# A change to a kernel

A Trainium2 kernel in raw Bass. Each change is traced through the code before it is run; then its result is given, and at the end why.

## The inputs

From the reference program:

~~~python
kernel_name = 'mk_seq_postln_d1_jaxref_r8_39c5bf'
~~~

The reference program's inputs, by name, type and shape:

~~~text
L0_attn_x: float32 [16, 256, 128]
L0_attn_Wg: float32 [128, 128]
L0_attn_bg: float32 [128]
L0_attn_Wv: float32 [128, 128]
L0_attn_bv: float32 [128]
L0_attn_Wo: float32 [128, 128]
L0_attn_bo: float32 [128]
L0_ffn_w_gate: float32 [352, 128]
L0_ffn_w_up: float32 [352, 128]
L0_ffn_w_down: float32 [128, 352]
~~~

## The kernel

This version passes the check below. Parts that the changes do not touch are left out, as marked.

~~~python
from contextlib import ExitStack
import concourse.bass as bass
from concourse import mybir
F32 = mybir.dt.float32
BF16 = mybir.dt.bfloat16
F16 = mybir.dt.float16
I32 = mybir.dt.int32
ALU = mybir.AluOpType
ACT = mybir.ActivationFunctionType
AX = mybir.AxisListType
P = 128
B, T, D = 16, 256, 128
NT = T // P
H = 16
HD = D // H
I = 352
# ... lines 17 to 21 left out
OW = HD + 1
VP = 32
HP = 3 * P
GROUPS = H // 4
GVR, YR, PR = 5, 4, 3
SCW = 384
ROUND = 1.5 * 2.0 ** 22
MASKED = -60000.0
# ... lines 30 to 51 left out
def before(step, b, hd=None):
# ... lines 53 to 61 left out
def layer(nc, x, x_turned, wgvT, WoT, bg, bv, bo, w_gate, w_up, w_down, out):
    with ExitStack() as ctx:
        def sb(name, shape, dt=F32):
            return ctx.enter_context(nc.sbuf_tensor(name, shape, dt))
# ... lines 66 to 68 left out
            return ctx.enter_context(nc.semaphore(name))
        identf = sb("identf", [P, P])
        ident16 = sb("ident16", [P, P], F16)
        onesf = sb("onesf", [P, P])
# ... lines 73 to 79 stand in the diff
        bgrow = sb("bgrow", [1, D])
        bias = sb("bias", [P, 2 * D])
        biasr = sb("biasr", [P, 2 * D])
        biasp = sb("biasp", [P, 2 * D], BF16)
        bias16 = sb("bias16", [P, 2 * D], BF16)
        borow = sb("borow", [1, D])
        bvcol = sb("bvcol", [P, 1])
        bvrep = sb("bvrep", [P, P])
        bgb, cvec = bias[:, 0:D], bias[:, D:2 * D]
        WQ = 6 * P + I
        wf = sb("wf", [P, WQ])
# ... lines 91 to 96 left out
        wdT = sb("wdT", [P, 3, D])
        x_res = sb("x_res", [P, 2, NT, D])
        xT = sb("xT", [P, 2, T])
        gv = sb("gv", [P, GVR, NT, 2 * H, VP])
# ... lines 101 to 108 left out
        Bf = sb("Bf", [P, NT * H, HD])
        B16 = sb("B16", [P, NT * H, 4, HD], F16)
        gw = sb("gw", [P, NT * H, HD])
# ... lines 112 to 123 stand in the diff
        y = sb("y", [P, NT, D])
        y1 = sb("y1", [P, YR, NT, D])
        st1 = sb("st1", [P, NT, 6])
        mv1 = sb("mv1", [P, NT, 2])
# ... lines 128 to 157 left out
        S = ps("S", [P, 3, 512])
        OT = ps("OT", [P, 512])
        WA = ps("WA", [P, 512])
        WB = ps("WB", [P, 512])
        WC = ps("WC", [P, 512])
        WD = ps("WD", [P, 512])
        WB16 = WB[:, :].bitcast(F16)
        ld_w = sem("ld_w")
        ld_b = sem("ld_b")
        ld_f = sem("ld_f")
        ld_x = [sem("ld_x0"), sem("ld_x1")]
        ld_r = [sem("ld_r0"), sem("ld_r1")]
        st_o = [sem("st_o0"), sem("st_o1")]
        c_pool = sem("c_pool")
        c_dve = sem("c_dve")
        s_setup = sem("s_setup")
        c_pe = sem("c_pe")
        s_gv = sem("s_gv")
        s_gvc = sem("s_gvc")
# ... lines 177 to 183 left out
        s_fit = sem("s_fit")
        s_sum = sem("s_sum")
# ... lines 186 to 190 left out
        s_BT = sem("s_BT")
# ... lines 192 to 194 left out
        s_ot = sem("s_ot")
        s_ob = sem("s_ob")
        s_on = sem("s_on")
        s_attn = sem("s_attn")
# ... lines 199 to 201 left out
        s_ln1 = sem("s_ln1")
# ... lines 203 to 276 left out
        def live(x):
            return 0 <= x < B
        def b3(ap, q=QB):
            return ap.rearrange("p (b q) -> p b q", q=q)
        def bc(ap, n):
            return ap.rearrange("p (b a) -> p b a", a=1).to_broadcast([P, ap.shape[-1], n])
        def after_last(eng, *uses):
            for x, s_read, n in uses:
                if live(x):
                    eng.wait_ge(s_read, n)
# ... lines 287 to 303 stand in the diff
                sp.dma_start(v[0:I - 2 * P, 2, :], w[2 * P:I]).then_inc(ld_f, 16)
            sp.dma_start(wf[:, 6 * P:WQ], w_down).then_inc(ld_f, 16)
            for t in range(FIRST, LAST + 2):
                if live(t + 3) and t + 3 >= 2:
                    need(sp, s_gv, t + 2)
                    sp.dma_start(xT[:, (t + 3) % 2, :], x_turned[t + 3]).then_inc(ld_x[(t + 3) % 2], 16)
                if live(t):
                    need(sp, s_ln1, 5 * (t - 2) + 1)
                    sp.dma_start(x_res[:, t % 2], xv[t]).then_inc(ld_r[t % 2], 16)
                if live(t - 5):
                    sp.wait_ge(s_yo, NT * (t - 5) + NT)
                    sp.dma_start(ov[t - 5], yo[:, (t - 5) % 2]).then_inc(st_o[(t - 5) % 2], 16)
            for k in range(2):
                sp.wait_ge(st_o[k], 16 * B // 2)
            with sp.If(flag_set(sp)):
                with sp.Fori(0, B) as b:
                    sp.wait_ge(r_step, before("x^T psum", b))
                    settle(sp)
                    sp.dma_start(r_x[:, :, :], xv[b]).then_inc(r_load, 16)
                    sp.wait_ge(r_step, before("out 1", b) + 1)
                    settle(sp)
                    sp.dma_start(ov[b], r_y1[:, :, :]).then_inc(r_store, 16)
                    sp.wait_ge(r_store, 16 * (b + 1))
# ... lines 327 to 371 stand in the diff
                pool.wait_ge(s_n2, 3 * x + 3)
                sd = seed[:, :].bitcast(F32)
                for k in steps:
                    src = sd if k == 0 else y0
# ... lines 376 to 379 left out
                    pool.tensor_tensor(nt0[:, :], src, src, ALU.mult).then_inc(s_rn, 1)
# ... lines 381 to 384 left out
                    pool.tensor_scalar(nt0[:, :], nt0[:, :], -0.5, 1.5, ALU.mult, ALU.add).then_inc(s_rn, 1)
                    pool.wait_ge(s_rn, 12 * x + 4 * k + 3)
                    pool.tensor_tensor(y0, nt0[:, :], src, ALU.mult).then_inc(s_rn, 1)
# ... lines 388 to 396 left out
            def h_times_scale(x, k):
                pool.wait_ge(s_hr, 4 * (NT * x + k) + 4)
                need(pool, s_hqT, NT * (x - 1) + k + 1)
                pool.tensor_tensor(b3(hq[:, k, 0:I]), b3(hm[:, k]), bc(hs[:, k], QB), ALU.mult).then_inc(s_hq, 1)
            def rstd(x, mv, ve, r, nm, nb, s_in, n_in, s_out):
                pool.wait_ge(s_in, n_in)
                settle(pool)
                pool.tensor_scalar(ve[:, :], mv[:, :, 1], 1.0, LN_EPS, ALU.mult, ALU.add).then_inc(s_out, 1)
                pool.tensor_scalar(nm[:, :], mv[:, :, 0], -1.0, 1.0, ALU.mult, ALU.mult).then_inc(s_out, 1)
                pool.wait_ge(s_out, 4 * x + 1)
                pool.tensor_tensor(r[:, :], ve[:, :], mhalf[:, 0:NT], ALU.pow).then_inc(s_out, 1)
                pool.wait_ge(s_out, 4 * x + 3)
                pool.tensor_tensor(nb[:, :], nm[:, :], r[:, :], ALU.mult).then_inc(s_out, 1)
            for t in range(FIRST, LAST + 1):
                if live(t + 2):
                    newton(t + 2, (0, 1))
                if live(t - 2):
# ... lines 414 to 423 stand in the diff
                    h_over_scale(t - 3, 0)
                if live(t + 2):
# ... lines 426 to 431 stand in the diff
                if live(t - 4):
                    rstd(t - 4, mv2, ve2, rstd2, nm2, nb2, s_ln2, 5 * (t - 4) + 5, s_rs2)
                if live(t - 3):
                    h_times_scale(t - 3, 1)
            with pool.If(flag_set(pool)):
                pool.memset(half4[:, :], 0.5).then_inc(r_ready, 1)
                with pool.Fori(0, B) as b:
# ... lines 439 to 441 left out
                    for n in ("", "2"):
                        pool.wait_ge(r_step, before("var%s + eps" % n, b))
                        settle(pool)
                        pool.tensor_scalar(r_ve[:, :], r_mv[:, :, 1], 1.0, LN_EPS, ALU.mult,
                                           ALU.add).then_inc(r_step, 1)
                        pool.wait_ge(r_step, before("rstd" + n, b))
                        settle(pool)
                        pool.tensor_tensor(r_rstd[:, :], r_ve[:, :], mhalf[:, 0:NT], ALU.pow).then_inc(r_step, 1)
        @block.scalar
        def _(act):
            def exps(x, p):
# ... lines 453 to 455 left out
                need(act, s_pv, group - PR + 1)
                for k in range(2):
                    hd = 2 * p + k
                    act.wait_ge(s_sc, H * x + hd + 1)
                    act.activation(Pm[:, group % PR, hd % 4, :], S[:, (H * x + hd) % 3, 0:SCW],
                                   ACT.Exp, scale=1.0 / ZS).then_inc(s_exp, 1)
            def ln_apply(yy, r, nb, dst, s_done):
                for k in range(NT):
                    act.activation(dst[:, k, :], yy[:, k, :], ACT.Identity, bias=nb[:, k:k + 1],
                                   scale=r[:, k:k + 1]).then_inc(s_done, 1)
# ... lines 466 to 472 stand in the diff
                act.activation(th[:, k, :], WC[:, 0:I], ACT.Tanh, scale=0.5).then_inc(s_th, 1)
            for t in range(FIRST, LAST + 1):
                exps(t, 0)
# ... lines 476 to 486 left out
                if live(t + 1):
                    act.wait_ge(s_A, t + 2)
                    need(act, s_sc, H * t)
                    act.activation(AT[:, (t + 1) % 2].rearrange("p c t -> p (c t)"), WB16, ACT.Copy).then_inc(s_AT, 1)
                exps(t, 3)
                if live(t - 4):
                    for k, bank in enumerate((WC, WD)):
                        act.wait_ge(s_hqT, NT * (t - 4) + k + 1)
                        need(act, s_dn, t - 4)
                        act.activation(hqT[:, k, :], bank[:, 0:HP], ACT.Copy).then_inc(s_hqTc, 1)
                exps(t, 4)
                if live(t + 1):
                    act.wait_ge(s_B, t + 2)
                    act.activation(BT[:, (t + 1) % 2].rearrange("p c t -> p (c t)"), WB16, ACT.Copy).then_inc(s_BT, 1)
# ... lines 501 to 503 left out
                if live(t - 1) or live(t - 2):
# ... lines 505 to 511 left out
                    act.activation(xaT[:, c0:c1], WC[:, c0:c1], ACT.Copy).then_inc(s_xac, 1)
                exps(t, 6)
                if live(t + 3):
                    x = t + 3
                    act.wait_ge(s_gv, x + 1)
# ... lines 517 to 522 left out
                    act.activation(gv[:, x % GVR, :, :, 0:HD].rearrange("p n h d -> p (n h) d"),
                                   WA[:, :].rearrange("p (q d) -> p q d", d=HD), ACT.Copy).then_inc(s_gvc, 1)
# ... lines 525 to 531 left out
            with act.If(flag_set(act)):
                with act.Fori(0, B) as b:
                    with act.Fori(0, H) as hd:
                        for k, (q0, q1) in enumerate(((0, P), (P, SCW))):
                            act.wait_ge(r_step, before("exp %d" % k, b, hd))
                            settle(act)
                            act.activation(r_p[:, q0:q1], r_c[:, q0:q1], ACT.Exp,
                                           scale=r_fit[:, k:k + 1]).then_inc(r_step, 1)
                    for k in range(NT):
                        act.wait_ge(r_step, before("tanh %d" % k, b))
                        settle(act)
# ... lines 543 to 566 stand in the diff
                if p == 0:
                    pe.wait_ge(s_AT, x + 1)
                    pe.wait_ge(s_BT, x + 1)
                need(pe, s_exp, H * x + 2 * p - 1)
                pair = [(2 * p + k, (H * x + 2 * p + k) % 3) for k in range(2)]
                for hd, bank in pair:
                    pe.matmul(S[:, bank, 0:SCW], ident16[:, :], mask16[:, :], start=True, stop=False)
                for kt, (q0, q1) in enumerate(((0, T), (T, SCW))):
                    for hd, bank in pair:
                        r, c = 32 * (hd % 4), hd // 4
                        i = pe.matmul(S[:, bank, q0:q1], AT[r:r + 32, x % 2, c, kt * P:(kt + 1) * P],
                                      BT[r:r + 32, x % 2, c, T - (q1 - q0):T], start=False, stop=(kt == 1))
                        if kt == 1:
                            i.then_inc(s_sc, 1)
# ... lines 581 to 587 stand in the diff
                if c % 2 == 0:
# ... lines 589 to 608 stand in the diff
                pe.matmul(WC[:, 0:I], lhs, wguT[:, 0:I], start=True, stop=True)
                pe.matmul(WD[:, 0:I], lhs, wguT[:, I:2 * I], start=True, stop=True).then_inc(s_gu, 1)
            def turn16(src, s_done):
                for c in range(4):
                    for n in range(NT):
                        i = pe.transpose(WB16[:, c * T + n * P:c * T + (n + 1) * P], src[:, n * H + 4 * c:n * H + 4 * c + 4].rearrange("p h r d -> p (h r d)"),
# ... lines 615 to 632 stand in the diff
                    after_last(pe, (t - 3, s_h, NT * (t - 3) + 2))
                    for k, bank in enumerate((WC, WD)):
                        pe.wait_ge(s_hq, NT * (t - 4) + k + 1)
                        for n in range(3):
                            i = pe.transpose(bank[:, n * P:(n + 1) * P], hq[:, k, n * P:(n + 1) * P], identf[:, :])
# ... lines 638 to 640 left out
                    pe.wait_ge(s_AT, t + 2)
                    pe.wait_ge(s_Blo, t + 2)
                    turn16(B16, s_B)
# ... lines 644 to 649 stand in the diff
                    for k in range(NT):
                        for n, (k0, kn) in enumerate(KC):
                            i = pe.matmul(WD[:, k * D:(k + 1) * D], hqT[0:kn, k, n * P:(n + 1) * P], wdT[0:kn, n, :],
# ... lines 653 to 657 left out
                if live(t - 1):
                    after_last(pe, *wc_last)
                    pe.wait_ge(s_attn, t)
                    for k in range(NT):
                        i = pe.transpose(WC[:, k * P:(k + 1) * P],
                                         attn[:, k * H:(k + 1) * H, :].rearrange("p h d -> p (h d)"), identf[:, :])
                    i.then_inc(s_aT, 1)
                if live(t - 2):
                    after_last(pe, *wc_last)
                    pe.wait_ge(s_xq, 9 * (t - 2) + 9)
                    for k in range(NT):
# ... lines 669 to 685 stand in the diff
                            i = pe.matmul(WB[:, qt * D:(qt + 1) * D], win16[:, blk * P:(blk + 1) * P],
                                          A16[:, kt * H:(kt + 1) * H, r, :], start=(n == 0), stop=(n == len(todo) - 1))
                    i.then_inc(s_win, 1)
# ... lines 689 to 709 stand in the diff
                        pe.matmul(WB[:, k * D:(k + 1) * D], xaT[:, k * P:(k + 1) * P], woT[:, :],
                                  start=(k == 0), stop=False)
                    pe.matmul(WB[:, 0:T].rearrange("p (n d) -> p n d", n=NT), ones16[:, :],
                              bias16[:, D:2 * D].rearrange("p (a d) -> p a d", a=1).to_broadcast([P, NT, D]),
# ... lines 714 to 716 left out
            pe.matmul(WC[:, 0:1], onesf[:, :], ok[:, 0:1], start=True, stop=True).then_inc(s_oksum, 1)
            def turn_back(dst, src, rows=P):
# ... lines 719 to 721 left out
            with pe.If(flag_set(pe)):
                with pe.Fori(0, B) as b:
# ... lines 724 to 727 left out
                    turn_back(WA, lambda n: r_x[:, n, :]).then_inc(r_step, 1)
                    pe.wait_ge(r_step, before("gv psum", b))
# ... lines 730 to 764 left out
                    turn_back(WA, lambda n: r_attn[:, n, :]).then_inc(r_step, 1)
# ... lines 766 to 773 left out
                    turn_back(WA, lambda n: r_n4[:, n * D:(n + 1) * D]).then_inc(r_step, 1)
# ... lines 775 to 782 left out
                    for k, bank in enumerate((WA, WB)):
                        for c, (k0, kn) in enumerate(KC):
                            i = pe.transpose(bank[0:kn, c * P:(c + 1) * P],
                                             r_n4[:, k * I + k0:k * I + k0 + kn], identf[:, :])
# ... lines 787 to 789 left out
                    for k in range(NT):
                        for c, (k0, kn) in enumerate(KC):
                            i = pe.matmul(WC[:, k * D:(k + 1) * D], r_hT[0:kn, k, c, :], wdT[0:kn, c, :],
                                          start=c == 0, stop=c == 2)
# ... lines 794 to 804 stand in the diff
                    .then_inc(c_dve, 1)
                dve.wait_ge(c_dve, 3)
                dve.tensor_scalar(wq_s[:, :], wq_max[:, :], 1.0 / 6.0, 1e-12, ALU.mult, ALU.max).then_inc(c_dve, 1)
                dve.wait_ge(c_dve, 4)
                dve.tensor_scalar(wq_max[:, :], wq_s[:, :], NUDGE, None, ALU.mult).then_inc(c_dve, 1)
                dve.wait_ge(c_dve, 5)
                dve.reciprocal(wq_r[:, :], wq_max[:, :]).then_inc(c_dve, 1)
                dve.wait_ge(c_dve, 6)
                dve.tensor_tensor(b3(wf[:, :]), b3(wf[:, :]), bc(wq_r[:, :], QB), ALU.mult).then_inc(c_dve, 1)
            def weights_exponent():
                dve.wait_ge(c_dve, 7)
                dve.tensor_scalar(wq_u[:, :].bitcast(I32), wf[:, :].bitcast(I32), 0x7F800000, None,
                                  ALU.bitwise_and).then_inc(c_dve, 1)
                dve.wait_ge(c_dve, 8)
                dve.tensor_scalar(wq_u[:, :], wq_u[:, :], 1.0, ROUND, ALU.max, ALU.mult).then_inc(c_dve, 1)
            def weights_round():
                dve.wait_ge(c_dve, 9)
                dve.tensor_tensor(wq_m[:, :], wf[:, :], wq_u[:, :], ALU.add).then_inc(c_dve, 1)
            def weights_grid():
                dve.wait_ge(c_dve, 10)
                dve.tensor_tensor(wq_m[:, :], wq_m[:, :], wq_u[:, :], ALU.subtract).then_inc(s_setup, 1)
# ... lines 826 to 838 stand in the diff
                if step == 0:
                    dve.wait_ge(s_gsq, x + 1)
                    dve.tensor_reduce(n2[:, x, :], gsq[:, :, :], AX.X, ALU.add).then_inc(s_n2, 1)
# ... lines 842 to 845 left out
                else:
                    dve.tensor_scalar(seed[:, :], seed[:, :], -1.0, float(0x5F3759DF), ALU.mult,
                                      ALU.add).then_inc(s_n2, 1)
            def sizes_in_range():
# ... lines 850 to 856 left out
                dve.tensor_reduce(ok[:, 0:1], ok[:, :], AX.X, ALU.min).then_inc(s_okmin, 1)
# ... lines 858 to 861 left out
            def ln_aggr(x, s, st, mv):
                dve.wait_ge(s, 5 * x + 3)
                settle(dve)
                for k in range(NT):
                    dve.bn_aggr(mv[:, k, :], st[:, k, :]).then_inc(s, 1)
            def gate(x, k):
                dve.wait_ge(s_th, NT * x + k + 1)
                need(dve, s_h, NT * x + k)
                dve.scalar_tensor_tensor(out=hh[:, :], in0=th[:, k, :], scalar=1.0, in1=WC[:, 0:I],
                                         op0=ALU.add, op1=ALU.mult).then_inc(s_hh, 1)
            def up(x, k):
                dve.wait_ge(s_hh, NT * x + k + 1)
                need(dve, s_hn, NT * (x - 1) + k + 1)
                dve.tensor_tensor(h[:, k, :], hh[:, :], WD[:, 0:I], ALU.mult).then_inc(s_h, 1)
            def round_h(x, k, step):
# ... lines 877 to 885 left out
                elif step == 2:
                    need(dve, s_hq, NT * (x - 1) + k + 1)
                    dve.tensor_tensor(hm[:, k], hn[:, k], hu[:, k], ALU.add).then_inc(s_hr, 1)
                else:
                    dve.tensor_tensor(hm[:, k], hm[:, k], hu[:, k], ALU.subtract).then_inc(s_hr, 1)
            def h_scale(x, step):
# ... lines 892 to 900 left out
                else:
                    need(dve, s_hrn, x)
                    dve.reciprocal(hr[:, :], hs[:, :, :].rearrange("p n b -> p (n b)")).then_inc(s_hs, 1)
# ... lines 904 to 930 left out
            for t in range(FIRST, LAST + 1):
                if live(t - 2):
                    dve.wait_ge(s_wo, t - 1)
                    dve.wait_ge(ld_r[t % 2], 16 * ((t - 2) // 2 + 1))
                    need(dve, s_y1, NT * (t - 2))
# ... lines 936 to 966 stand in the diff
                    dve.wait_ge(s_Bhi, t + 2)
                    need(dve, s_B, t + 1)
                    dve.tensor_tensor(B16[:, :, 1:4:2, :], twice(Bf), B16[:, :, 0:3:2, :], ALU.subtract).then_inc(s_Blo, 1)
                if live(t - 3):
                    h_scale(t - 3, 1)
                if live(t + 2):
                    dve.wait_ge(s_rn, 12 * (t + 2) + 12)
                    dve.wait_ge(s_gvc, t + 3)
# ... lines 975 to 984 left out
                if live(t - 1):
                    dve.wait_ge(s_ob, t)
                    o = WA[:, 0:NT * H * OW].rearrange("p (q e) -> p q e", e=OW)
                    dve.reciprocal(orec[:, :], o[:, :, HD]).then_inc(s_on, 1)
                if live(t - 2):
                    quant_x(t - 2, 3)
                if live(t - 1):
                    dve.wait_ge(s_on, t)
                    need(dve, s_aT, t - 1)
                    dve.tensor_tensor(attn[:, :, :], o[:, :, 0:HD], bc(orec[:, :], HD), ALU.mult).then_inc(s_attn, 1)
# ... lines 995 to 997 left out
                if live(t + 2):
                    dve.wait_ge(s_Ahi, t + 3)
                    need(dve, s_A, t + 2)
                    dve.tensor_tensor(A16[:, :, 2:4, :], twice(gh), A16[:, :, 0:2, :], ALU.subtract).then_inc(s_Alo, 1)
                if live(t - 2):
# ... lines 1003 to 1010 stand in the diff
                    round_h(t - 3, 0, 2)
                if live(t - 4):
                    dve.wait_ge(s_dn, t - 3)
                    need(dve, s_yo, NT * (t - 4))
                    dve.tensor_tensor(y2[:, :, :], y1[:, (t - 4) % YR],
                                      WD[:, 0:T].rearrange("p (n d) -> p n d", n=NT), ALU.add).then_inc(s_ln2, 1)
# ... lines 1017 to 1019 left out
                    ln_sums(t - 4, s_ln2, y2, st2)
                if live(t - 3):
                    round_h(t - 3, 1, 0)
# ... lines 1023 to 1029 stand in the diff
                if live(t - 3):
                    round_h(t - 3, 1, 1)
                if live(t + 2):
                    dve.wait_ge(s_fit, n + 1)
                    dve.tensor_reduce(rs[:, :], gw[:, :, :], AX.X, ALU.add).then_inc(s_fit, 1)
                if live(t - 3):
                    round_h(t - 3, 1, 2)
                if live(t + 2):
                    dve.wait_ge(s_fit, n + 2)
                    dve.tensor_scalar(den[:, :], rs[:, :], 0.5 / T, 1.0, ALU.mult, ALU.add).then_inc(s_fit, 1)
                if live(t - 3):
                    round_h(t - 3, 1, 3)
# ... lines 1042 to 1049 stand in the diff
                    gene_size(t + 3, 0)
                if live(t - 2):
                    up(t - 2, 0)
# ... lines 1053 to 1062 stand in the diff
            dve.tensor_scalar(flag[:, :], WC[0:1, 0:1], P - 0.5, None, ALU.is_lt).then_inc(s_flag, 1)
            def quantise(b, name, src, n):
                nb = n // QB
                small = 1e-12 if name == "x" else 2e-12
# ... lines 1067 to 1070 left out
                dve.tensor_reduce(mx, b3(src), AX.X, ALU.max, apply_absolute_value=True).then_inc(r_step, 1)
# ... lines 1072 to 1079 left out
                dve.reciprocal(rec, mx).then_inc(r_step, 1)
                dve.wait_ge(r_step, before(name + "/scale", b))
                settle(dve)
                dve.tensor_tensor(b3(val), b3(src), bc(rec, QB), ALU.mult).then_inc(r_step, 1)
# ... lines 1084 to 1092 left out
                dve.tensor_tensor(val, val, u, ALU.add).then_inc(r_step, 1)
                dve.wait_ge(r_step, before(name + " grid", b))
                settle(dve)
                dve.tensor_tensor(val, val, u, ALU.subtract).then_inc(r_step, 1)
# ... lines 1097 to 1099 left out
            def layer_norm(b, n, dst):
# ... lines 1101 to 1108 left out
                for k in range(NT):
                    dve.wait_ge(r_step, before(("out %d" if n else "y1 %d") % k, b))
                    settle(dve)
                    dve.tensor_scalar(dst[:, k, :], r_y[:, k, :], r_mv[:, k, 0:1], r_rstd[:, k:k + 1],
                                      ALU.subtract, ALU.mult).then_inc(r_step, 1)
            def general_head(b, hd):
# ... lines 1115 to 1126 left out
                dve.tensor_copy(r_geneT[:, :], WA[0:HD, 0:T]).then_inc(r_step, 1)
# ... lines 1128 to 1132 left out
                dve.tensor_scalar(r_q[:, :], WA[:, 0:SCW], 1.0, 1e-8, ALU.mult, ALU.add).then_inc(r_step, 1)
                dve.wait_ge(r_step, before("1/norms", b, hd))
                settle(dve)
                dve.reciprocal(r_q[:, :], r_q[:, :]).then_inc(r_step, 1)
                dve.wait_ge(r_step, before("corr", b, hd))
                settle(dve)
                dve.tensor_tensor(r_c[:, :], WC[:, 0:SCW], r_q[:, :], ALU.mult).then_inc(r_step, 1)
# ... lines 1140 to 1155 left out
                for k, (q0, q1) in enumerate(((0, P), (P, SCW))):
                    dve.wait_ge(r_step, before("row sum %d" % k, b, hd))
                    settle(dve)
                    dve.tensor_reduce(r_sum[:, k:k + 1], r_c[:, q0:q1], AX.X, ALU.add).then_inc(r_step, 1)
                dve.wait_ge(r_step, before("denom", b, hd))
                settle(dve)
                dve.tensor_scalar(r_den[:, :], r_sum[:, :], 0.5 / T, 1.0, ALU.mult, ALU.add).then_inc(r_step, 1)
                dve.wait_ge(r_step, before("1/denom", b, hd))
                settle(dve)
                dve.reciprocal(r_rden[:, :], r_den[:, :]).then_inc(r_step, 1)
# ... lines 1166 to 1171 left out
                dve.reciprocal(r_fit[:, :], r_uden[:, :]).then_inc(r_step, 1)
                dve.wait_ge(r_step, before("weighted", b, hd))
                settle(dve)
                dve.tensor_scalar(r_c[:, :], r_c[:, :], 0.5, 0.5, ALU.mult, ALU.add).then_inc(r_step, 1)
# ... lines 1176 to 1178 left out
                for k, (q0, q1) in enumerate(((0, P), (P, SCW))):
                    dve.wait_ge(r_step, before("exp sum %d" % k, b, hd))
                    settle(dve)
                    dve.tensor_reduce(r_sum[:, k:k + 1], r_p[:, q0:q1], AX.X, ALU.add).then_inc(r_step, 1)
                dve.wait_ge(r_step, before("1/exp sum", b, hd))
                settle(dve)
                dve.reciprocal(r_rden[:, :], r_sum[:, :]).then_inc(r_step, 1)
                dve.wait_ge(r_step, before("P^T", b, hd))
                settle(dve)
                dve.tensor_copy(r_pT[:, :], WA[:, 0:SCW]).then_inc(r_step, 1)
# ... lines 1189 to 1193 left out
            with dve.If(flag_set(dve)):
                for k, j in enumerate((1, 0)):
                    dve.tensor_copy(winr[:, k * P:(k + 1) * P], win16[:, j * P:(j + 1) * P]).then_inc(r_ready, 1)
                dve.wait_ge(r_ready, 3)
                dve.tensor_copy(winr[:, 2 * P:SCW], win16[:, P:2 * P]).then_inc(r_step, 1)
                with dve.Fori(0, B) as b:
                    dve.wait_ge(r_step, before("x^T", b))
                    settle(dve)
                    dve.tensor_copy(r_xT[:, :], WA[:, 0:T]).then_inc(r_step, 1)
# ... lines 1203 to 1205 left out
                    dve.tensor_tensor(r_g[:, :, :], both[:, :, 0:D],
                                      bgb.rearrange("p (a d) -> p a d", a=1).to_broadcast([P, NT, D]),
                                      ALU.add).then_inc(r_step, 1)
# ... lines 1209 to 1216 left out
                    dve.tensor_reduce(r_n[:, :], r_gsq[:, :, :].rearrange("p n (h d) -> p (n h) d", d=HD),
                                      AX.X, ALU.add).then_inc(r_step, 1)
# ... lines 1219 to 1222 left out
                    dve.tensor_copy(r_xT[:, :], WA[:, 0:T]).then_inc(r_step, 1)
                    dve.wait_ge(r_step, before("x + projection", b))
                    settle(dve)
                    dve.tensor_tensor(r_y[:, :, :], r_x[:, :, :],
                                      WB[:, 0:T].rearrange("p (n d) -> p n d", n=NT), ALU.add).then_inc(r_step, 1)
# ... lines 1228 to 1279 left out
~~~

## The check

Each version is built for the chip and then run in the instruction-level simulator with its race detector on. The run must end, and the outputs must be finite and agree with the reference within bounds. A version can fail by a data race, a semaphore race, a deadlock, NaN or inf, wrong values, a read of memory that it has not written, or a refusal by the build. The simulator fills memory that was never written with NaN and refuses most reads of bytes that still belong to an earlier tile.

## Change 1, to the kernel above

~~~diff
--- before.py
+++ after.py
@@ -73,7 +73,7 @@
         ones16 = sb("ones16", [P, P], BF16)
         mask16 = sb("mask16", [P, SCW], F16)
         win16 = sb("win16", [P, SCW], F16)
-        pick = sb("pick", [P, 4, OW])
+        pick = sb("pick", [P, 2, 4, OW])
         mhalf = sb("mhalf", [P, 4])
         wgv = sb("wgv", [P, 2 * D])
         woT = sb("woT", [P, D])
@@ -112,12 +112,13 @@
         rs = sb("rs", [P, NT * H])
         den = sb("den", [P, NT * H])
         rden = sb("rden", [P, NT * H])
+        tot = sb("tot", [P, H])
         rtot = sb("rtot", [P, H])
         fit = sb("fit", [P, NT * H])
         AT = sb("AT", [P, 2, 4, T], F16)
         BT = sb("BT", [P, 2, 4, T], F16)
         Pm = sb("Pm", [P, PR, 4, SCW])
-        OTs = sb("OTs", [P, 2, 2 * T])
+        OTs = sb("OTs", [P, 2, T])
         orec = sb("orec", [P, NT * H])
         attn = sb("attn", [P, NT * H, HD])
         xaT = sb("xaT", [P, 2 * T])
@@ -287,17 +288,18 @@
                     return
         def twice(t):
             return t[:, :, :].rearrange("p q (r d) -> p q r d", r=1).to_broadcast([P, NT * H, 2, HD])
+        gv_flat = gv[:, :, :, :, :].rearrange("p r n q e -> p (r n q e)")
         block = ctx.enter_context(nc.Block())
         @block.sync
         def _(sp):
+            sp.dma_start(xT[:, 0, :], x_turned[0]).then_inc(ld_x[0], 16)
             sp.dma_start(wgv[:, :], wgvT).then_inc(ld_w, 16)
-            sp.dma_start(xT[:, 0, :], x_turned[0]).then_inc(ld_x[0], 16)
-            sp.dma_start(bgrow[:, :], bg.rearrange("(a n) -> a n", a=1)).then_inc(ld_b, 16)
+            sp.dma_start(bgrow[:, :], bg.rearrange("(a n) -> a n", a=1)).then_inc(ld_w, 16)
             sp.dma_start(borow[:, :], bo.rearrange("(a n) -> a n", a=1)).then_inc(ld_b, 16)
             sp.dma_start(bvcol[:, :], bv.rearrange("(n a) -> n a", a=1)).then_inc(ld_b, 16)
             sp.dma_start(woT[:, :], WoT).then_inc(ld_b, 16)
             sp.dma_start(xT[:, 1, :], x_turned[1]).then_inc(ld_x[1], 16)
-            sp.wait_ge(c_pool, 2)
+            sp.wait_ge(c_pool, 3)
             for n, w in enumerate((w_gate, w_up)):
                 v = wf[:, n * 3 * P:(n + 1) * 3 * P].rearrange("p (c k) -> p c k", k=P)
                 sp.dma_start(v[:, 0:2, :], w[0:2 * P].rearrange("(c p) k -> p c k", p=P)).then_inc(ld_f, 16)
@@ -327,45 +329,50 @@
                     settle(sp)
         @block.gpsimd
         def _(pool):
+            pool.memset(onesf[:, :], 1.0).then_inc(c_pool, 1)
             for n in range(2):
                 pool.memset(wf[:, (3 * n + 2) * P:(3 * n + 3) * P], 0.0).then_inc(c_pool, 1)
-            pool.memset(onesf[:, :], 1.0).then_inc(c_pool, 1)
-            pool.memset(ones16[:, :], 1.0).then_inc(c_pool, 1)
             pool.memset(identf[:, :], 0.0).then_inc(c_pool, 1)
-            pool.wait_ge(c_pool, 5)
+            pool.memset(win16[:, :], 1.0).then_inc(c_pool, 1)
+            pool.wait_ge(c_pool, 4)
             pool.affine_select(out=identf[:, :], in_=identf[:, :], compare_op=ALU.not_equal, fill=1.0,
                                base=0, pattern=[[-1, P]], channel_multiplier=1).then_inc(c_pool, 1)
-            pool.memset(bias16[:, :], 0.0).then_inc(c_pool, 1)
-            pool.wait_ge(c_pool, 7)
-            pool.tensor_copy(ident16[:, :], identf[:, :]).then_inc(c_pool, 1)
-            pool.wait_ge(c_dve, 2)
-            pool.tensor_copy(biasp[:, :], bias[:, :]).then_inc(c_pool, 1)
-            pool.wait_ge(c_pool, 9)
-            pool.tensor_copy(bias16[0:1, :], biasp[0:1, :]).then_inc(c_pool, 1)
-            pool.tensor_tensor(biasr[:, :], bias[:, :], biasp[:, :], ALU.subtract).then_inc(c_pool, 1)
-            pool.wait_ge(c_pool, 11)
-            pool.tensor_copy(biasp[:, :], biasr[:, :]).then_inc(c_pool, 1)
-            pool.wait_ge(c_pool, 12)
-            pool.tensor_copy(bias16[32:33, :], biasp[32:33, :]).then_inc(c_pool, 1)
-            pool.wait_ge(c_pool, 13)
-            pool.tensor_tensor(biasr[:, :], biasr[:, :], biasp[:, :], ALU.subtract).then_inc(c_pool, 1)
-            pool.wait_ge(c_pool, 14)
-            pool.tensor_copy(bias16[64:65, :], biasr[64:65, :]).then_inc(c_pool, 1)
-            pool.wait_ge(c_pool, 15)
-            pool.memset(win16[:, :], 1.0).then_inc(c_pool, 1)
-            pool.memset(mask16[:, :], 0.0).then_inc(c_pool, 1)
-            pool.memset(mhalf[:, :], -0.5).then_inc(c_pool, 1)
-            pool.wait_ge(c_pool, 18)
-            for m, fill in ((win16, 0.0), (mask16, MASKED)):
+            pool.wait_ge(c_pool, 5)
+            def band(m, fill):
                 for k, sign in ((0, 1), (1, -1), (2, 1)):
                     blk = m[:, k * P:(k + 1) * P]
                     pool.affine_select(out=blk, in_=blk, compare_op=ALU.is_ge, fill=fill, base=0,
                                        pattern=[[sign, P]], channel_multiplier=-sign).then_inc(c_pool, 1)
-            pool.tensor_copy(pick[:, :, :], identf[:, :].rearrange("p (g e) -> p g e", e=VP)[:, :, 0:OW])\
-                .then_inc(c_pool, 1)
+            band(win16, 0.0)
+            pool.wait_ge(c_pool, 6)
+            pool.tensor_copy(ident16[:, :], identf[:, :]).then_inc(c_pool, 1)
+            def constants():
+                pool.memset(ones16[:, :], 1.0).then_inc(c_pool, 1)
+                pool.memset(bias16[:, :], 0.0).then_inc(c_pool, 1)
+                pool.memset(mhalf[:, :], -0.5).then_inc(c_pool, 1)
+                pool.memset(mask16[:, :], 0.0).then_inc(c_pool, 1)
+                pool.wait_ge(c_pool, 14)
+                band(mask16, MASKED)
+                for k in range(2):
+                    pool.tensor_copy(pick[:, k], identf[:, :].rearrange("p (g e) -> p g e", e=VP)
+                                     [:, :, k * OW:(k + 1) * OW]).then_inc(c_pool, 1)
+                pool.wait_ge(c_dve, 2)
+                pool.tensor_copy(biasp[:, :], bias[:, :]).then_inc(c_pool, 1)
+                pool.wait_ge(c_pool, 20)
+                pool.tensor_copy(bias16[0:1, :], biasp[0:1, :]).then_inc(c_pool, 1)
+                pool.tensor_tensor(biasr[:, :], bias[:, :], biasp[:, :], ALU.subtract).then_inc(c_pool, 1)
+                pool.wait_ge(c_pool, 22)
+                pool.tensor_copy(biasp[:, :], biasr[:, :]).then_inc(c_pool, 1)
+                pool.wait_ge(c_pool, 23)
+                pool.tensor_copy(bias16[32:33, :], biasp[32:33, :]).then_inc(c_pool, 1)
+                pool.wait_ge(c_pool, 24)
+                pool.tensor_tensor(biasr[:, :], biasr[:, :], biasp[:, :], ALU.subtract).then_inc(c_pool, 1)
+                pool.wait_ge(c_pool, 25)
+                pool.tensor_copy(bias16[64:65, :], biasr[64:65, :]).then_inc(c_pool, 1)
+                pool.wait_ge(c_pool, 26)
             def values_rest():
                 pool.memset(gv[:, :, :, H:2 * H, HD:OW], 1.0).then_inc(c_pool, 1)
-                pool.memset(gv[:, :, :, H:2 * H, OW:VP], 0.0).then_inc(c_pool, 1)
+                pool.memset(gv[:, :, :, H - 1:2 * H, OW:VP], 0.0).then_inc(c_pool, 1)
                 pool.memset(hq[:, :, I:HP], 0.0).then_inc(c_pool, 1)
             def newton(x, steps):
                 y0 = rn[:, :]
@@ -414,10 +421,8 @@
                     rstd(t - 2, mv1, ve1, rstd1, nm1, nb1, s_ln1, 5 * (t - 2) + 5, s_rs1)
                 if live(t + 2):
                     newton(t + 2, (2,))
-                if t == -2:
-                    values_rest()
                 if live(t + 1):
-                    pool.wait_ge(s_fit, 7 * (t + 1) + 7)
+                    pool.wait_ge(s_fit, 8 * (t + 1) + 8)
                     need(pool, s_B, t + 1)
                     pool.tensor_copy(B16[:, :, 0:3:2, :], twice(Bf)).then_inc(s_Bhi, 1)
                 if live(t - 3):
@@ -426,6 +431,10 @@
                     pool.wait_ge(s_gh, t + 3)
                     need(pool, s_A, t + 2)
                     pool.tensor_copy(A16[:, :, 0:2, :], twice(gh)).then_inc(s_Ahi, 1)
+                if t == -2:
+                    constants()
+                if t == -1:
+                    values_rest()
                 if live(t - 3):
                     h_over_scale(t - 3, 1)
                     h_times_scale(t - 3, 0)
@@ -466,7 +475,7 @@
             def values_out(x, half):
                 act.wait_ge(s_pv, GROUPS * x + 2 * half + 2)
                 need(act, s_ob, x)
-                act.activation(OTs[:, half, :], OT[:, :], ACT.Copy).then_inc(s_ot, 1)
+                act.activation(OTs[:, half, :], OT[:, 0:T], ACT.Copy).then_inc(s_ot, 1)
             def tanh(x, k):
                 act.wait_ge(s_gu, NT * x + k + 1)
                 need(act, s_hh, NT * x + k - 1)
@@ -543,24 +552,26 @@
                         act.activation(r_th[:, :], WA[:, 0:I], ACT.Tanh, scale=0.5).then_inc(r_step, 1)
         @block.tensor
         def _(pe):
-            pe.wait_ge(c_pool, 3)
-            pe.wait_ge(ld_b, 16 * 4)
-            pe.wait_ge(c_dve, 1)
-            pe.matmul(WC[:, 0:D], onesf[0:1, :], bgrow[:, :], start=True, stop=True)
-            pe.matmul(WC[:, D:2 * D], bvrep[:, :], woT[:, :], start=True, stop=False)
-            pe.matmul(WC[:, D:2 * D], onesf[0:1, :], borow[:, :], start=False, stop=True).then_inc(c_pe, 1)
-            pe.wait_ge(ld_w, 16)
-            pe.wait_ge(c_pool, 15)
-            def turn_weights():
+            def biases():
+                pe.wait_ge(ld_b, 16 * 3)
+                pe.wait_ge(c_dve, 1)
+                pe.matmul(WC[:, 0:D], onesf[0:1, :], bgrow[:, :], start=True, stop=True)
+                pe.matmul(WC[:, D:2 * D], bvrep[:, :], woT[:, :], start=True, stop=False)
+                pe.matmul(WC[:, D:2 * D], onesf[0:1, :], borow[:, :], start=False, stop=True).then_inc(c_pe, 1)
+            def turn_gate_up_weights():
                 pe.wait_ge(c_dve, 11)
                 for n, bank in ((0, WC), (1, WD)):
                     for c, (k0, kn) in enumerate(KC):
                         src = wf[0:kn, (3 * n + c) * P:(3 * n + c + 1) * P]
-                        pe.transpose(bank[:, k0:k0 + kn], src, identf[0:kn, 0:kn])
+                        i = pe.transpose(bank[:, k0:k0 + kn], src, identf[0:kn, 0:kn])
+                i.then_inc(c_pe, 1)
+            def turn_down_weights():
+                pe.wait_ge(c_dve, 13)
                 for c, (k0, kn) in enumerate(KC):
-                    i = pe.transpose(S[0:kn, 2, c * P:(c + 1) * P], wf[:, 6 * P + k0:6 * P + k0 + kn],
-                                     identf[:, :])
+                    i = pe.transpose(WD[0:kn, c * P:(c + 1) * P], wf[:, 6 * P + k0:6 * P + k0 + kn], identf[:, :])
                 i.then_inc(c_pe, 1)
+            pe.wait_ge(c_pool, 1)
+            pe.wait_ge(ld_w, 16 * 2)
             def scores(x, p):
                 if not live(x):
                     return
@@ -581,7 +592,6 @@
             def values(x, c):
                 if not live(x):
                     return
-                col = T * (c % 2)
                 if c == 0:
                     pe.wait_ge(s_gvc, x + 1)
                 pe.wait_ge(s_exp, H * x + 4 * c + 4)
@@ -589,20 +599,21 @@
                     need(pe, s_ot, 2 * x + c // 2)
                 for kt, (q0, q1) in enumerate(((0, T), (T, SCW))):
                     for g in range(4):
-                        i = pe.matmul(OT[VP * g:VP * (g + 1), col + T - (q1 - q0):col + T],
-                                      gv[:, x % GVR, kt, H + 4 * c + g, :], Pm[:, (GROUPS * x + c) % PR, g, q0:q1],
-                                      start=(kt == 0), stop=(kt == 1))
+                        at = VP * (2 * H * (NT * (x % GVR) + kt) + H + 4 * c + g) - OW * (c % 2)
+                        i = pe.matmul(OT[VP * g:VP * (g + 1), T - (q1 - q0):T], gv_flat[:, at:at + VP],
+                                      Pm[:, (GROUPS * x + c) % PR, g, q0:q1],
+                                      start=(kt == 0 and c % 2 == 0), stop=(kt == 1 and c % 2 == 1))
                 i.then_inc(s_pv, 1)
             def values_back(x):
-                after_last(pe, (x + 2, s_fit, 7 * (x + 2) + 5))
+                after_last(pe, (x + 2, s_fit, 8 * (x + 2) + 5))
                 after_last(pe, (x + 3, s_gvc, x + 4))
                 need(pe, s_attn, x)
                 pe.wait_ge(s_ot, 2 * x + 2)
                 for n in range(NT):
-                    for c in range(GROUPS):
-                        o = (n * H + 4 * c) * OW
-                        i = pe.matmul(WA[:, o:o + 4 * OW], OTs[:, c // 2, T * (c % 2) + n * P:T * (c % 2) + (n + 1) * P],
-                                      pick[:, :, :].rearrange("p g e -> p (g e)"), start=True, stop=True)
+                    for half in range(2):
+                        o = (n * H + 8 * half) * OW
+                        i = pe.matmul(WA[:, o:o + 8 * OW], OTs[:, half, n * P:(n + 1) * P],
+                                      pick[:, :, :, :].rearrange("p c g e -> p (c g e)"), start=True, stop=True)
                 i.then_inc(s_ob, 1)
             def gate_up(x, k):
                 lhs = xaT[:, T + k * P:T + (k + 1) * P]
@@ -615,18 +626,23 @@
                                          ident16[:, :])
                 i.then_inc(s_done, 1)
             for t in range(FIRST, LAST + 1):
+                if t == -1:
+                    pe.wait_ge(c_pool, 26)
                 if t == 0:
-                    pe.wait_ge(c_dve, 15)
-                    pe.wait_ge(c_pool, 28)
+                    pe.wait_ge(c_pool, 29)
                 scores(t, 0)
                 if live(t - 3):
                     pe.wait_ge(s_h, NT * (t - 3) + 1)
                     gate_up(t - 3, 1)
+                if t == 1:
+                    turn_gate_up_weights()
                 scores(t, 1)
                 values(t - 1, 3)
                 if live(t + 1):
-                    after_last(pe, (t - 2, s_ln1, 5 * (t - 2) + 1), (t + 1, s_fit, 7 * (t + 1) + 1))
+                    after_last(pe, (t - 2, s_ln1, 5 * (t - 2) + 1), (t + 1, s_fit, 8 * (t + 1) + 1))
                     pe.wait_ge(s_Alo, t + 2)
+                    if t == -1:
+                        pe.wait_ge(c_pool, 9)
                     turn16(A16, s_A)
                 scores(t, 2)
                 if live(t - 4):
@@ -644,6 +660,8 @@
                 if live(t - 1):
                     values_back(t - 1)
                 values(t, 0)
+                if t == 1:
+                    turn_down_weights()
                 scores(t, 4)
                 if live(t - 4):
                     pe.wait_ge(s_hqTc, NT * (t - 4) + NT)
@@ -669,17 +687,26 @@
                         i = pe.transpose(WC[:, T + k * P:T + (k + 1) * P], xm[:, k * D:(k + 1) * D], identf[:, :])
                     i.then_inc(s_xqT, 1)
                 if live(t + 3):
-                    after_last(pe, (t - 1, s_attn, t), (t + 1, s_fit, 7 * (t + 1) + 5), (t + 2, s_gvc, t + 3))
+                    after_last(pe, (t - 1, s_attn, t), (t + 1, s_fit, 8 * (t + 1) + 5), (t + 2, s_gvc, t + 3))
                     pe.wait_ge(ld_x[(t + 3) % 2], 16 * ((t + 3) // 2 + 1))
                     for k in range(NT):
                         pe.matmul(WA[:, k * 2 * D:(k + 1) * 2 * D], xT[:, (t + 3) % 2, k * P:(k + 1) * P], wgv[:, :],
                                   start=(k == 0), stop=False)
-                    pe.matmul(WA[:, :].rearrange("p (n k) -> p n k", n=NT)[:, :, 0:D], ones16[:, :],
-                              bias16[:, 0:D].rearrange("p (a d) -> p a d", a=1).to_broadcast([P, NT, D]),
-                              start=False, stop=True).then_inc(s_gv, 1)
+                    genes = WA[:, :].rearrange("p (n k) -> p n k", n=NT)[:, :, 0:D]
+                    if t < -1:
+                        pe.matmul(genes, onesf[0:1, :], bgrow[:, :].rearrange("p (a d) -> p a d", a=1)
+                                  .to_broadcast([1, NT, D]), start=False, stop=True).then_inc(s_gv, 1)
+                    else:
+                        pe.matmul(genes, ones16[:, :],
+                                  bias16[:, 0:D].rearrange("p (a d) -> p a d", a=1).to_broadcast([P, NT, D]),
+                                  start=False, stop=True).then_inc(s_gv, 1)
+                    if t == -3:
+                        biases()
                 if live(t + 2):
                     after_last(pe, (t + 1, s_BT, t + 2), (t - 2, s_ln1, 5 * (t - 2) + 1))
                     pe.wait_ge(s_Alo, t + 3)
+                    if t == -2:
+                        pe.wait_ge(c_pool, 9)
                     for qt, blks in ((0, ((0, 0),)), (1, ((1, 0), (2, 1)))):
                         todo = [(blk, kt, r) for blk, kt in blks for r in (0, 2)]
                         for n, (blk, kt, r) in enumerate(todo):
@@ -689,21 +716,18 @@
                 values(t, 1)
                 scores(t, 6)
                 if live(t - 2):
+                    if t == 2:
+                        pe.wait_ge(c_dve, 15)
                     pe.wait_ge(s_xac, t)
                     after_last(pe, (t - 4, s_ln2, 5 * (t - 4) + 1), (t - 3, s_h, NT * (t - 3) + 2))
                     gate_up(t - 2, 0)
-                if t == -1:
-                    turn_weights()
                 scores(t, 7)
                 if live(t + 2):
                     after_last(pe, (t + 3, s_gvc, t + 4), (t - 1, s_attn, t))
-                    pe.wait_ge(s_fit, 7 * (t + 2) + 4)
-                    for k in range(NT):
-                        i = pe.matmul(WA[:, 0:H], onesf[:, :], rden[:, k * H:(k + 1) * H],
-                                      start=(k == 0), stop=(k == NT - 1))
-                    i.then_inc(s_sum, 1)
+                    pe.wait_ge(s_fit, 8 * (t + 2) + 4)
+                    pe.matmul(WA[:, 0:NT * H], onesf[:, :], rden[:, :], start=True, stop=True).then_inc(s_sum, 1)
                 if live(t - 1):
-                    after_last(pe, (t + 2, s_fit, 7 * (t + 2) + 1), (t + 1, s_BT, t + 2),
+                    after_last(pe, (t + 2, s_fit, 8 * (t + 2) + 1), (t + 1, s_BT, t + 2),
                                (t - 2, s_ln1, 5 * (t - 2) + 1))
                     pe.wait_ge(s_xac, t)
                     for k in range(NT):
@@ -794,11 +818,9 @@
                     i.then_inc(r_step, 1)
         @block.vector
         def _(dve):
-            dve.wait_ge(ld_b, 16 * 4)
-            dve.wait_ge(c_pool, 3)
+            dve.wait_ge(ld_b, 16 * 3)
+            dve.wait_ge(c_pool, 1)
             dve.tensor_scalar(bvrep[:, :], onesf[:, :], bvcol[:, 0:1], None, ALU.mult).then_inc(c_dve, 1)
-            dve.wait_ge(c_pe, 1)
-            dve.tensor_copy(bias[:, :], WC[:, 0:2 * D]).then_inc(c_dve, 1)
             def weights_to_scale():
                 dve.wait_ge(ld_f, 16 * 5)
                 dve.tensor_reduce(wq_max[:, :], b3(wf[:, :]), AX.X, ALU.max, apply_absolute_value=True)\
@@ -826,13 +848,15 @@
             def weights_scaled():
                 dve.wait_ge(s_setup, 1)
                 dve.tensor_tensor(b3(wf[:, :]), b3(wq_m[:, :]), bc(wq_s[:, :], QB), ALU.mult).then_inc(c_dve, 1)
-            def weights_turned():
+            def gate_up_weights():
                 dve.wait_ge(c_pe, 2)
                 dve.tensor_copy(wguT[:, 0:I], WC[:, 0:I]).then_inc(c_dve, 1)
                 dve.tensor_copy(wguT[:, I:2 * I], WD[:, 0:I]).then_inc(c_dve, 1)
-                dve.tensor_scalar(wdT[:, 0:2, :].rearrange("p c n -> p (c n)"), S[:, 2, 0:2 * P], 0.5, None,
+            def down_weights():
+                dve.wait_ge(c_pe, 3)
+                dve.tensor_scalar(wdT[:, 0:2, :].rearrange("p c n -> p (c n)"), WD[:, 0:2 * P], 0.5, None,
                                   ALU.mult).then_inc(c_dve, 1)
-                dve.tensor_scalar(wdT[0:I - 2 * P, 2, :], S[0:I - 2 * P, 2, 2 * P:3 * P], 0.5, None,
+                dve.tensor_scalar(wdT[0:I - 2 * P, 2, :], WD[0:I - 2 * P, 2 * P:3 * P], 0.5, None,
                                   ALU.mult).then_inc(c_dve, 1)
             def gene_size(x, step):
                 need(dve, s_n2, 3 * x + step)
@@ -936,31 +960,31 @@
                     dve.tensor_tensor(y[:, :, :], x_res[:, t % 2],
                                       WB[:, 0:T].rearrange("p (n d) -> p n d", n=NT), ALU.add).then_inc(s_ln1, 1)
                 if live(t + 1):
-                    n = 7 * (t + 1)
+                    n = 8 * (t + 1)
                     dve.wait_ge(s_sum, t + 2)
-                    dve.reciprocal(rtot[:, :], WA[:, 0:H]).then_inc(s_fit, 1)
+                    dve.tensor_reduce(tot[:, :], WA[:, 0:NT * H].rearrange("p (n h) -> p h n", n=NT), AX.X, ALU.add)\
+                        .then_inc(s_fit, 1)
                 if live(t - 2):
                     ln_sums(t - 2, s_ln1, y, st1)
                 if live(t + 1):
                     dve.wait_ge(s_fit, n + 5)
+                    dve.reciprocal(rtot[:, :], tot[:, :]).then_inc(s_fit, 1)
+                if live(t - 2):
+                    ln_aggr(t - 2, s_ln1, st1, mv1)
+                if live(t + 1):
+                    dve.wait_ge(s_fit, n + 6)
                     dve.tensor_tensor(fit[:, :].rearrange("p (n h) -> p n h", n=NT),
                                       rden[:, :].rearrange("p (n h) -> p n h", n=NT),
                                       rtot[:, :].rearrange("p (a h) -> p a h", a=1)
                                       .to_broadcast([P, NT, H]), ALU.mult).then_inc(s_fit, 1)
-                if live(t - 2):
-                    ln_aggr(t - 2, s_ln1, st1, mv1)
                 if live(t + 1):
-                    dve.wait_ge(s_fit, n + 6)
+                    dve.wait_ge(s_fit, n + 7)
                     need(dve, s_Blo, t + 1)
                     dve.scalar_tensor_tensor(out=Bf[:, :, :], in0=gh[:, :, :], scalar=ZS / 2, in1=bc(fit[:, :], HD),
                                              op0=ALU.mult, op1=ALU.mult).then_inc(s_fit, 1)
-                if t == -2:
-                    weights_to_scale()
                 if live(t - 3):
                     gate(t - 3, 1)
                     up(t - 3, 1)
-                if t == -2:
-                    weights_exponent()
                 if live(t - 3):
                     h_scale(t - 3, 0)
                 if live(t + 1):
@@ -1003,8 +1027,6 @@
                     quant_x(t - 2, 6)
                     quant_x(t - 2, 7)
                     quant_x(t - 2, 8)
-                if t == -2:
-                    weights_round()
                 if live(t - 3):
                     round_h(t - 3, 0, 0)
                     round_h(t - 3, 0, 1)
@@ -1023,7 +1045,7 @@
                 if live(t - 4):
                     ln_aggr(t - 4, s_ln2, st2, mv2)
                 if live(t + 2):
-                    n = 7 * (t + 2)
+                    n = 8 * (t + 2)
                     dve.wait_ge(s_win, t + 3)
                     dve.tensor_tensor(gw[:, :, :].rearrange("p h d -> p (h d)"), gh[:, :, :].rearrange("p h d -> p (h d)"),
                                       WB[:, 0:T], ALU.mult).then_inc(s_fit, 1)
@@ -1042,8 +1064,6 @@
                 if live(t + 2):
                     dve.wait_ge(s_fit, n + 3)
                     dve.reciprocal(rden[:, :], den[:, :]).then_inc(s_fit, 1)
-                if t == -2:
-                    weights_grid()
                 if live(t - 2):
                     gate(t - 2, 0)
                 if live(t + 3):
@@ -1053,10 +1073,19 @@
                 if live(t + 3):
                     gene_size(t + 3, 1)
                     gene_size(t + 3, 2)
-                if t == -2:
+                if t == -3:
+                    dve.wait_ge(c_pe, 1)
+                    dve.tensor_copy(bias[:, :], WC[:, 0:2 * D]).then_inc(c_dve, 1)
+                if t == -1:
+                    weights_to_scale()
+                if t == 0:
+                    weights_exponent()
+                    weights_round()
+                    weights_grid()
                     weights_scaled()
-                if t == -1:
-                    weights_turned()
+                    gate_up_weights()
+                if t == 1:
+                    down_weights()
                 if t == B - 2:
                     sizes_in_range()
             dve.wait_ge(s_oksum, 1)
~~~

### Trace

1. Hunks in order.
- `pick` becomes [P,2,4,OW]; `tot` is new; `OTs` halves to [P,2,T].
- sync: x_turned[0] goes first; bgrow now counts on `ld_w` (32 in all), `ld_b` 48; the wf loads wait `c_pool` 3.
- gpsimd: setup is reordered, part of it into `constants()` at t=-2; `values_rest` moves to t=-1 and its zero memset starts at head H-1; `s_fit` has 8 per step.
- scalar: OT[:, 0:T] is copied.
- tensor: biases at t=-3, gate/up turn at t=1, down turn at t=1 into WD, values accumulate two groups in one OT half through `gv_flat`, `values_back` has 4 matmuls, row totals are one matmul of NT*H columns.
- vector: bias copy at t=-3, `tot` reduce, weight steps at t=-1, 0, 1.

2. c_pool count: onesf 1; wf memsets 2, 3; identf 4; win16 5; identf select 6; band(win16) 7–9; ident16 10; ones16 11, bias16 12, mhalf 13, mask16 14; band 15–17; pick 18, 19; biasp 20; bias16 row 21; biasr 22; biasp 23; row 24; biasr 25; row 26; values_rest 27–29. `pool.wait_ge(c_pool, 4)` precedes the identf select, 5 covers win16, 14 covers mask16, and 20, 22, 23, 24, 25 each name the producer. The copy of biasp at 23 overwrites what 21 and 22 read; the wait is 22. The numbers agree.

3. Is a wait of c_pool 3 for the wf loads and 1 for onesf right? The wf memsets are increments 2 and 3, onesf is 1. Pool updates come from one engine in its order, so 3 means all three. Closed.

4. Are pick's reads of identf ordered? They need increment 6; `pool.wait_ge(c_pool, 14)` stands before. Its columns: identf is viewed as 4 groups of 32, slice k*OW to (k+1)*OW; OW=9, so 0..8 and 9..17, inside 32. The select matrix picks row 32g+9k+e for group (k,g). Flattened "c g e" gives 72 columns, per half o=(n*16+8*half)*9, heads 8half+4k+g. The order matches 4c+g.

5. values: at = VP*(2H*(NT*slot+kt)+H+4c+g) − OW*(c%2). For odd c the 32 columns start 9 before head 4c+g, so they hold the previous head's columns 23..31 and then its own 0..22. Output rows 32g+0..8 thus receive the previous head's columns 23..31, which are in OW:VP and zero; rows 9..17 receive d and the one. For c=1, g=0 the previous head is H+3. For c even there is no shift, and H-1 is never reached: c=0 starts at H exactly. The odd cases with g=0 reach H+4c-1, at least H+3. Memset H-1:2H is merely wider. Rows 9..17 of an even group come from columns 9..17, zero. The sum is right. Would the gv copies clobber columns OW:VP? `gv[..., 0:HD]` writes only 0:8.

6. Could the widened memset of head H-1, columns 9..31, race? The scalar's copy writes 0:HD of all heads, disjoint bytes. Reads of those columns are guarded at t=0 by `pe.wait_ge(c_pool, 29)`, before values(0,0). values(t-1,3) at t=0 has x=-1 and is not live.

7. PSUM flags for OT: four 32-column outputs per group, each in its own quadrant. kt=0 writes columns 0:256 with start for even c; kt=1 writes 128 columns, T-128 to T, without start; then odd c, start False over 0:256 accumulates, and the last carries stop. The skill says first_mm clears bank × the quadrants written, so each g clears only its own. Odd c continues with bits set on all 256 columns. Good. For c=2 start again overwrites; the visible `need(pe, s_ot, 2 * x + c // 2)` under a left-out condition guards it: for c=2, value 2x+1, half 0 copied. For c=0 it is 2x, the previous step's half 1. The condition line is not printed. `values_out` waits `s_pv` 4x+2half+2, so both groups are in. Formerly the bank was shared by the same halves; the same ordering suffices.

8. values_back: OTs[:, half, n*P:(n+1)*P] is [128,128], all rows written: rows 0..31 of each quadrant by the 32-column matmul. Rows 18..31 come from columns 18..31 or 9..22, zero, finite. Output 72 columns per matmul, total 288 ≤ 512. Each has start=True in one bank, clearing bits only; nothing accumulates. Closed.

9. Row totals: old code accumulated two column halves; new writes 32 columns n*H+h; `tot` reduces "p (n h) -> p h n" over n. Correct. s_fit per step: gw 1, rs 2, den 3, rden 4, tot 5, rtot 6, fit 7, Bf 8. `wait_ge(s_fit, n+5)` precedes reciprocal, n+6 fit, n+7 Bf, pool waits 8(t+1)+8. WA's last read is tot, increment 5: `after_last(... 8*(x+2)+5)` fits both places. `WB` read by gw is 1. PE's rden wait is +4. Are there leftover 7 multiples in omitted lines? `s_fit, n + 1` and `n + 2` show relative forms; nothing printed contradicts. Is rden overwritten before fit(x) reads it? fit(t+1) is earlier on DVE than the reciprocal into rden for t+2, and `dve.wait_ge(s_fit, n + 7)` stands between them. For x=t+1, n is 8(t+1) through to the later reassignment. Good.

10. Startup order: t=-3. PE matmul for x=0 waits `c_pool` 1 and `ld_w` 32, then ld_x. For t<-1 (x=0,1) genes use onesf[0:1] and bgrow, K=1 fp32; the accumulate joins fp32 matmuls. bgrow is covered by ld_w 32, two DMAs, full total. Then biases() writes WC, waiting ld_b 48 and c_dve 1; c_dve 1 is the bvrep. DVE copies bias at the end of t=-3 with c_pe 1, giving c_dve 2. gene_size(0, ...) depends on s_gsq from s_gv of x=0; PE issues s_gv before biases. No cycle. identf and others are not used by PE at t=-3, since x=-1 is dead.

11. t=-2: PE does live(t+3)=1 with onesf, then window sums for x=0: s_Alo 1, c_pool 9 (win16). Alo needs Ahi, pool at t=-2, printed before `constants()`. constants waits c_dve 2, met at DVE t=-3. Pool at t=-2 calls newton(0) first, waiting s_n2 3, from DVE t=-3 gene_size steps 0..2, before the bias copy. No cycle. h_over_scale is dead.

12. t=-1: PE waits c_pool 26, before anything else. constants end at 26 in Pool t=-2 and need only c_dve 2. turn16(A16) uses ident16 at 10; `c_pool` 9 there is surpassed by 26. live(t+3)=2 uses bias16: 26 covers it. Pool at t=-1: newton(1), needs s_n2 of x=1, DVE at t=-2; B16 needs s_fit 8, DVE at t=-1, which needs s_sum 1, PE at t=-2, issued before. Fine.

13. scores(0,·) at t=0 uses mask16 and ident16: 17 < 26. Are WC and WD safe? mhalf first is read by `rstd` at t=2, and Pool writes it earlier.

14. Weights: c_dve: bvrep 1, bias 2, max 3 (end t=-1), s 4, nudge 5, recip 6, wf 7; t=0: exponent 8, 9; round 10; grid s_setup 1; scaled 11; `gate_up_weights` at DVE end t=0 waits c_pe 2. c_pe 2 comes from turn_gate_up_weights at PE t=1, after scores(1,0). Does PE reach it while DVE is blocked at the end of t=0? PE at t=0 needs from DVE: everything in DVE's t=0 body precedes the wait. PE at t=1 first: scores(1,0), waiting s_AT 2, s_BT 2 and `s_exp` 16-1=15. s_BT 2 from ACT at t=0, needing s_B 2, needing s_Blo 2: DVE at t=0 (x=t+1=1). Good. s_exp from ACT exps(0,7) at t=0; ACT at t=0 needs s_gv for x=3 and s_xac? live(t-1) dead at t=0. gate_up(-2) dead at t=1. So turn is reached, waiting c_dve 11, done. No cycle.

15. Does PE's t=0 end need DVE past gate_up? PE at t=0 with live(t+2)=2: s_fit 8*2+4, printed in DVE t=0 before. gene_size(3) precedes too. Then ACT needs nothing later. Fine.

16. Banks at turn_gate_up: WC and WD at t=1. WC's previous use was biases, read by DVE before c_dve 2, and c_dve 11 ordered. WD unused. The transposes carry different column ranges. DVE copies at end t=0, c_dve 12, 13. WC next written at PE t=1, attn transposes for x=0: `after_last(pe, *wc_last)` is left out in part, but those are old-step uses; `pe.wait_ge(s_attn, t)` with t=1 is s_attn 1, made by DVE at t=1, after gate_up_weights in queue. Increments follow completion, but the copy is an earlier instruction on the same engine. Also turn_down_weights waits c_dve 13 earlier on PE, before that point. Both copies thus have completed.

17. turn_down writes WD after c_dve 13, rows 0:kn; c_pe 3. DVE `down_weights` at end of t=1 waits c_pe 3, giving 14, 15. WD is next written by gate_up(0,0) at PE t=2, after `pe.wait_ge(c_dve, 15)`; that also covers wguT. At t=1 gate_up(-1) is dead. DVE at t=1 end: no wait on PE past t=1. Does PE at t=1 need DVE at t=2? No. First wdT use is t=4. Third block rows 0:96 are read, 96 written, since kn=I-2P=96. Good.

18. wf reads by PE at t=1: scaled (11) done. Wf tail rows: memsets. wf is loaded on five DMAs: 2+2+1=5, ld_f 80. Good.

19. sync xT: t=-3 DMA slot handling is unchanged. SBUF: pick +144 B, tot +64, OTs −2048; smaller. fp32 K=1 moving AP with a zero step is [1,2,128], output strided within one bank; ones16 used the same shape.

20. Fallback block uses `pick`, `turn_*`? Printed lines do not show it. Its winr reads win16. A flag-path read of OTs is not printed.

21. Weighing: no fault was found. The riskiest new access is the shifted `gv_flat[:, at:at + VP]`, closed by `gv[:, :, :, H - 1:2 * H, OW:VP]` zeroed and `pe.wait_ge(c_pool, 29)`. The other risk is DVE's end-of-t=0 wait on c_pe 2, closed by PE needing nothing of DVE's t=1 before it. The forecast is a pass.

Verdict before the run: it passes the check (chance of passing: 80 in 100).

### Result

The version passed the check.

## Why change 1 passed

A near version failed with a data race:

~~~text
RaceCondition: Single-core race (core 0)
WRITE(wf) without proper synchronization with prior op WRITE(wf) which is Pool instruction #7, but this WRITE is only synchronized with Pool instructions through #6. The current op is SDMA packets on HWDGE queue of SP (qSPDynamicHW) engines 0,1,2,3,4,5,6,7,8,9,10,11,12,13,14,15 (#10 on engine 0).
Prior Instruction I-203 :  PL Memset out=[dt.float32@wf_set+640:[[1120, 128], [1, 128]]] mode=Const constant=0  update:S[c_pool]++1
[cut]
~~~

From that version to this one:

~~~diff
--- before.py
+++ after.py
@@ -300,5 +300,5 @@
             sp.dma_start(woT[:, :], WoT).then_inc(ld_b, 16)
             sp.dma_start(xT[:, 1, :], x_turned[1]).then_inc(ld_x[1], 16)
-            sp.wait_ge(c_pool, 2)
+            sp.wait_ge(c_pool, 3)
             for n, w in enumerate((w_gate, w_up)):
                 v = wf[:, n * 3 * P:(n + 1) * 3 * P].rearrange("p (c k) -> p c k", k=P)
@@ -560,5 +560,5 @@
                 pe.matmul(WC[:, D:2 * D], onesf[0:1, :], borow[:, :], start=False, stop=True).then_inc(c_pe, 1)
             def turn_gate_up_weights():
-                pe.wait_ge(c_dve, 10)
+                pe.wait_ge(c_dve, 11)
                 for n, bank in ((0, WC), (1, WD)):
                     for c, (k0, kn) in enumerate(KC):
@@ -567,5 +567,5 @@
                 i.then_inc(c_pe, 1)
             def turn_down_weights():
-                pe.wait_ge(c_dve, 12)
+                pe.wait_ge(c_dve, 13)
                 for c, (k0, kn) in enumerate(KC):
                     i = pe.transpose(WD[0:kn, c * P:(c + 1) * P], wf[:, 6 * P + k0:6 * P + k0 + kn], identf[:, :])
@@ -717,4 +717,6 @@
                 scores(t, 6)
                 if live(t - 2):
+                    if t == 2:
+                        pe.wait_ge(c_dve, 15)
                     pe.wait_ge(s_xac, t)
                     after_last(pe, (t - 4, s_ln2, 5 * (t - 4) + 1), (t - 3, s_h, NT * (t - 3) + 2))
~~~

The easiest break is the order of Pool's zero fill of `wf` and the DMA into the same columns. The change puts `pool.memset(onesf[:, :], 1.0)` first, so the two `wf` memsets give `c_pool` increments 2 and 3 instead of 1 and 2. The SP queue loads `v[0:I - 2 * P, 2, :]` over rows 0 to 95 of those zeroed blocks, and `sp.wait_ge(c_pool, 3)` now covers both memsets.

The near version kept `sp.wait_ge(c_pool, 2)`, which is met by `onesf` and the first `wf` memset. Its message names exactly that: the DMA's WRITE(wf) is synchronized with Pool only through #6, while #7 is the Memset at `wf_set+640`. 640 is (3·1+2)·128, the third block of `w_up`. A late memset could zero weights already loaded.

The rule is a count in the code: a wait must be at least the position of the last increment it is meant to cover. The old kernel was protected because the `wf` memsets were its first two increments. The other lines that differ change `c_dve` waits on the tensor queue; the printed part of the message says nothing of them.

On a chip. No chip run of this version is shown, and a pass in the simulator leaves that open.

The trace in hindsight. The forecast was right. Step 3 closed the reported race: the `wf` memsets are increments 2 and 3, so 3 covers both, the second of which is the Memset that the near version's message names. Steps 14 to 18 took the `c_dve` waits that also differ. The last step ranked the shifted `gv_flat` read above it as riskiest.

Step 7 is false where it says "The condition line is not printed": `if c % 2 == 0:` is printed just above the `need(pe, s_ot, 2 * x + c // 2)` line, and its values 2x and 2x+1 stand. Step 2 is false where it says that 24 names the producer: the subtract after `pool.wait_ge(c_pool, 24)` reads `biasr` from 22 and `biasp` from 23, and 24 is the row copy into `bias16`. Step 20 is false for `turn_*` as written, since the printed fallback calls `turn_back`, which the change does not touch.

Steps 10 and 14 lean on lines left out for `s_gsq` and the last `exps` calls, and step 16 on `wc_last`. The pass settles those doubts in the simulator only.

To carry over. When a setup block is reordered on an engine that counts one shared semaphore, recount every wait on that semaphore, on that engine and on all other engines, including the DMA queue's, against the new position of the increments it must cover.
